# A change to a kernel

A Trainium2 kernel in raw Bass. Each change is traced through the code before it is run; then its result is given, and at the end why.

## The inputs

From the reference program:

~~~python
kernel_name = 'mk_conv_preact_d2_conv_nchw256_r4_310a32'
~~~

The reference program's inputs, by name, type and shape:

~~~text
x: float32 [8, 64, 16, 16]
L0_conv_mask: float32 [8, 1, 32, 32]
L1_conv_weight: float32 [16, 16, 3, 3]
L1_conv_alphas: float32 [1, 16]
L1_conv_betas: float32 [1, 16]
L1_conv_bias: float32 [64]
~~~

## The kernel

This version passes the check below. Parts that the changes do not touch are left out, as marked.

~~~python
from contextlib import ExitStack
import concourse.bass as bass
from concourse import mybir
import numpy as np
N, C, H, W = 8, 64, 16, 16
HW = H * W
UNITS = 2
IPU = 2
G = 8
L = G * G
P = 128
TAPS = 9
R = 4
OC = C // R
BLOCKS = R // 2
GN_EPS = 1e-5
SCALE = 10.0
MASK_SIDE = 32
ROUND = 1.5 * 2.0 ** 23
FILL = {"x": 8, "statistics": 4, "high f of unit 0": 5, "low f of unit 0": 1, "high f of unit 1": 4,
        "low f of unit 1": 3, "sums of unit 0": 2}
F_SCALE = 16.0
Y_SCALE = 16.0
P_SCALE = 256.0
W_SCALE = 256.0
X1_SCALE = F_SCALE * P_SCALE
MIN_NORM2 = (1e-4 * F_SCALE) ** 2
SHIFTS = [(0, 0), (0, 1), (0, -1), (1, 0), (-1, 0), (1, 1), (1, -1), (-1, 1), (-1, -1)]
C_AVG, C_EYE = 0, P
# ... lines 30 to 32 left out
K_DIAG = K_FUSE2 + 3 * P
K_SHIFT = K_DIAG + L
K16_COLS = K_SHIFT + len(SHIFTS) * P
def constants():
# ... lines 37 to 44 left out
    for half in (0, L):
# ... lines 46 to 50 left out
        for n, (s, t) in enumerate(SHIFTS):
            for a in range(G):
                for b in range(G):
                    if 0 <= a - s < G and 0 <= b - t < G:
                        k[half + G * (a - s) + b - t, K_SHIFT + n * P + half + G * a + b] = 1
    return c, k
def build(nc, x, mask, weight, par, c32, k16, out):
    fp32, fp16 = mybir.dt.float32, mybir.dt.float16
    ALU = mybir.AluOpType
    ACT = mybir.ActivationFunctionType
    AX = mybir.AxisListType
    with ExitStack() as ctx:
        def sb(name, *shape, dt=fp32):
            return ctx.enter_context(nc.sbuf_tensor(name, list(shape), dt))
        def sem(name):
            return ctx.enter_context(nc.semaphore(name))
        def per_unit(name, *shape, dt=fp32):
            return [sb(f"{name}{u}", *shape, dt=dt) for u in range(UNITS)]
        xh = per_unit("xh", P, IPU, HW)
        xg = sb("xg", P, UNITS, IPU, HW)
        c_sb = sb("c_sb", P, C32_COLS)
        k_sb = sb("k_sb", P, K16_COLS, dt=fp16)
# ... lines 73 to 90 left out
        class Norm:
            def __init__(self, name):
                self.stats = sb(name + "_stats", P, IPU, 6)
                self.mv = sb(name + "_mv", P, IPU, 2)
                self.mean = sb(name + "_mean", P, IPU)
                self.dif = sb(name + "_dif", P, IPU)
                self.dif2 = sb(name + "_dif2", P, IPU)
                self.var = sb(name + "_var", P, IPU)
                self.ln = sb(name + "_ln", P, IPU)
                self.y0 = sb(name + "_y0", P, IPU)
                self.ya = sb(name + "_ya", P, IPU)
                self.yb = sb(name + "_yb", P, IPU)
                self.rstd = sb(name + "_rstd", P, IPU)
        norm = [[Norm(f"gn{i}{u}") for u in range(UNITS)] for i in range(2)]
        xn = per_unit("xn", P, IPU, L)
        fst = per_unit("fst", P, 3, 2 * IPU, (G + 2) * G, dt=fp16)
        fmv = per_unit("fmv", P, 2 * IPU, 2, (G + 2) ** 2, dt=fp16)
        fq = per_unit("fq", P, IPU, 4, L)
        gdiag = per_unit("gdiag", P, IPU, L)
        n2, n2c, nln, ny0, nya, nyb, rnorm = (per_unit(t, P, IPU) for t in (
            "n2", "n2c", "nln", "ny0", "nya", "nyb", "rnorm"))
        y32 = per_unit("y32", P, IPU, L)
        yh = per_unit("yh", P, IPU, L + 2, dt=fp16)
        yl = per_unit("yl", P, IPU, L + 2, dt=fp16)
        eh = per_unit("eh", P, IPU, (G + 2) * G, dt=fp16)
        el = per_unit("el", P, IPU, (G + 2) * G, dt=fp16)
        z = per_unit("z", P, IPU, L)
        nmax = per_unit("nmax", P, IPU)
        e_sb = per_unit("e_sb", P, IPU, L)
        esum = per_unit("esum", P, IPU)
        erec = per_unit("erec", P, IPU)
        p32 = per_unit("p32", P, IPU, L)
        pst = per_unit("pst", P, 3, 2 * IPU, (G + 2) * G, dt=fp16)
        bh = per_unit("bh", P, IPU, 4, L, dt=fp16)
        bl = per_unit("bl", P, IPU, 4, L, dt=fp16)
        fth = per_unit("fth", P, 4, IPU, C, dt=fp16)
        ftl = per_unit("ftl", P, 4, IPU, C, dt=fp16)
        eye_x1 = sb("eye_x1", P, P)
        x1 = per_unit("x1", P, IPU, HW)
        x1b = per_unit("x1b", P, IPU * HW)
        x2 = per_unit("x2", P, IPU, HW)
        x2h = per_unit("x2h", P, IPU, H + 2, W + 2, dt=fp16)
        x2l = per_unit("x2l", P, IPU, H + 2, W + 2, dt=fp16)
        o_sb = per_unit("o_sb", P, IPU * HW)
        idle = sb("idle", P, 512, dt=fp16)
        bank = [ctx.enter_context(nc.psum_tensor(f"bank{i}", [P, 512], fp32)) for i in range(8)]
        x_in = [sem(f"x_in{u}") for u in range(UNITS)]
        xg_in, c_in, eye_in, k_in, w_in, par_in, mask_in = map(sem, (
            "xg_in", "c_in", "eye_in", "k_in", "w_in", "par_in", "mask_in"))
        stored = [sem(f"stored{u}") for u in range(UNITS)]
        zeros_f, zeros_y, zeros_p, zeros_x2, zeros_w, ones_set = map(sem, (
            "zeros_f", "zeros_y", "zeros_p", "zeros_x2", "zeros_w", "ones_set"))
        idle_set = sem("idle_set")
        pool_step, dve_step, act_step = map(sem, ("pool_step", "dve_step", "act_step"))
        mask_row, mask_bc, keep_ready = map(sem, ("mask_row", "mask_bc", "keep_ready"))
        wden_ready, wrec_ready, walpha_ready = map(sem, ("wden_ready", "wrec_ready", "walpha_ready"))
        wexp_ready, w32_ready, wh_ready, wl_ready = map(sem, ("wexp_ready", "w32_ready", "wh_ready", "wl_ready"))
        moments, groups, var_ready, mean_ready, gn_y0 = map(sem, (
            "moments", "groups", "var_ready", "mean_ready", "gn_y0"))
        xn_ready, fh_center, fl_center, fq_ready = map(sem, ("xn_ready", "fh_center", "fl_center", "fq_ready"))
        f_copied = [[sem(f"f_copied{u}{part}") for part in range(2)] for u in range(UNITS)]
        gram_done, n2_ready, norm_y0, y32_ready, yh_ready, yl_ready = map(sem, (
            "gram_done", "n2_ready", "norm_y0", "y32_ready", "yh_ready", "yl_ready"))
        rnorm_ready = sem("rnorm_ready")
        y1_done, eh_ready, el_ready, y2_done, z_ready, e_ready = map(sem, (
            "y1_done", "eh_ready", "el_ready", "y2_done", "z_ready", "e_ready"))
        p32_ready, ph_center, pl_center = map(sem, ("p32_ready", "ph_center", "pl_center"))
        p_copied = [[sem(f"p_copied{u}{part}") for part in range(2)] for u in range(UNITS)]
        ft_done, fth_ready, ftl_ready, b_done, bh_ready, bl_ready = map(sem, (
            "ft_done", "fth_ready", "ftl_ready", "b_done", "bh_ready", "bl_ready"))
        eye_x1_ready, dec_done, x1_ready, x1b_ready = map(sem, ("eye_x1_ready", "dec_done", "x1_ready", "x1b_ready"))
        x2_ready, x2h_ready, x2l_ready, conv_done, out_ready = map(sem, (
            "x2_ready", "x2h_ready", "x2l_ready", "conv_done", "out_ready"))
        block = ctx.enter_context(nc.Block())
        def half(i):
            return slice(64 * i, 64 * i + 64)
        def rows(ap):
            return ap.rearrange("p i (a b) -> p i a b", b=G)
        def flat(t):
            letters = "abcd"[:len(t.shape) - 1]
            return t[:] if len(letters) == 1 else t[:].rearrange(
                f"p {' '.join(letters)} -> p ({' '.join(letters)})")
        def of(part):
            return slice(IPU * part, IPU * part + IPU)
        def inner(ap):
            side = G + 2
            return ap.rearrange("p i (a b) -> p i a b", b=side)[:, :, 1:side - 1, 1:side - 1]
        u2 = range(UNITS)
        gram_ps = [bank[u][:, 0:IPU * L].rearrange("p (i s) -> p i s", i=IPU) for u in u2]
        y2_ps = gram_ps
# ... lines 181 to 190 left out
        def _(sp):
            xv = x.rearrange("(g u h) c s -> u (h c) g s", u=UNITS, g=2)
            sp.dma_start(xh[0][:, :, :], xv[0]).then_inc(x_in[0], 16)
            sp.dma_start(w_sb[:, :, :], weight).then_inc(w_in, 16)
            sp.dma_start(mask_sb[:, :], mask).then_inc(mask_in, 16)
            sp.dma_start(k_sb[:, :], k16).then_inc(k_in, 16)
            sp.dma_start(c_sb[:, C_EYE:C32_COLS], c32[:, C_EYE:C32_COLS]).then_inc(eye_in, 16)
            xv = x.rearrange("(g i) c s -> g c i s", g=2)
            for g in range(2):
                sp.dma_start(xg[half(g), :, :, :].rearrange("p u h s -> p (u h) s"), xv[g]).then_inc(xg_in, 16)
            ov = out.rearrange("(g u h) c s -> u h g c s", u=UNITS, g=2)
            for u in u2:
                for h in range(IPU):
                    sp.wait_ge(out_ready, IPU * u + h + 1)
                    sp.dma_start(ov[u, h], o_sb[u][:, HW * h:HW * h + HW]).then_inc(stored[u], 16)
            for u in u2:
                sp.wait_ge(stored[u], 32)
        @block.gpsimd
        def _(pool):
            steps = 0
            def link(i):
                nonlocal steps
                i.then_inc(pool_step, 1)
                steps += 1
                pool.wait_ge(pool_step, steps)
            def zero(tiles, done):
                for t in tiles:
                    pool.memset(flat(t).bitcast(fp32), 0.0).then_inc(done, 1)
            zero([idle], idle_set)
            pool.memset(ones[:, :], 1.0).then_inc(ones_set, 1)
            link(pool.memset(mpad[:], 0.0))
            zero(yh + yl + eh + el, zeros_y)
            zero(pst, zeros_p)
            zero([wh, wl], zeros_w)
            pool.wait_ge(mask_in, 16)
            m = mask_sb[:, :].rearrange("p (a r b s) -> p a r b s", a=G, r=4, b=G)
            for s in range(2):
                link(pool.tensor_tensor(mrow[:, :, :, s], m[:, :, 0, :, s], m[:, :, 1, :, s], ALU.add))
            link(pool.tensor_tensor(mcell[:], mrow[:, :, :, 0], mrow[:, :, :, 1], ALU.add))
            link(pool.tensor_scalar(mcell[:], mcell[:], 0.25, ROUND, ALU.mult, ALU.add))
            link(pool.tensor_scalar(mpad[:, 1:G + 1, 1:G + 1], mcell[:], ROUND, 1.0, ALU.subtract, ALU.mult))
            link(pool.tensor_tensor(mh1[:], mpad[:, :, 0:G], mpad[:, :, 1:G + 1], ALU.add))
            link(pool.tensor_tensor(mh2[:], mh1[:], mpad[:, :, 2:G + 2], ALU.add))
            link(pool.tensor_tensor(mv1[:], mh2[:, 0:G, :], mh2[:, 1:G + 1, :], ALU.add))
            link(pool.tensor_tensor(mv2[:], mv1[:], mh2[:, 2:G + 2, :], ALU.add))
            pool.tensor_scalar(mrow1[:, :].rearrange("p (a b) -> p a b", a=G), mv2[:], 0.0, 1.0,
                               ALU.is_equal, ALU.mult).then_inc(mask_row, 1)
            def f_by_parity(u, j):
                for q in range(2):
                    pool.tensor_scalar(
                        fq[u][:, j, 2 * q:2 * q + 2, :].rearrange("p s (a b) -> p s a b", a=G),
                        xh[u][:, j, :].rearrange("p (a r b s) -> p r s a b", a=G, r=2, b=G)[:, q],
                        norm[0][u].mean[:, j:j + 1], norm[0][u].rstd[:, j:j + 1],
                        ALU.subtract, ALU.mult).then_inc(fq_ready, 1)
            pool.wait_ge(xn_ready, 1)
            f_by_parity(0, 0)
            for b in range(BLOCKS):
                pool.wait_ge(wexp_ready, b + 1)
                pool.tensor_scalar(wden[:, b, :], wexp[:, b, :], 1.0, 1.0 / W_SCALE, ALU.add,
                                   ALU.mult).then_inc(wden_ready, 1)
            f_by_parity(0, 1)
            pool.wait_ge(xn_ready, 2)
            for j in range(IPU):
                f_by_parity(1, j)
            zero(x2h + x2l, zeros_x2)
            pool.wait_ge(walpha_ready, BLOCKS)
            for b in range(BLOCKS):
                pool.wait_ge(wrec_ready, 2 * b + 2)
                w3 = lambda t: t[:, b, :].rearrange("p (k o) -> p k o", k=TAPS)
                pool.tensor_tensor(w32[:, :, OC * b:OC * b + OC], w3(walpha), w3(wrec),
                                   ALU.mult).then_inc(w32_ready, 1)
            pool.wait_ge(wh_ready, 4)
            pool.wait_ge(zeros_w, 2)
            pool.wait_ge(zeros_x2, 2 * UNITS)
            for g in range(2):
                for src in range(2):
                    o = BLOCKS * OC * src
                    pool.tensor_tensor(wl[half(g), :, C * g + o:C * g + o + C // 2], w32[half(src), :, :],
                                       wh[half(src), :, C * src + o:C * src + o + C // 2],
                                       ALU.subtract).then_inc(wl_ready, 1)
        @block.scalar
        def _(act):
            act.preload_act_table_set("natural_log_exp_and_others")
            xv = x.rearrange("(g u h) c s -> u (h c) g s", u=UNITS, g=2)
            act.dma_start(c_sb[:, 0:C_EYE], c32[:, 0:C_EYE]).then_inc(c_in, 16)
            act.dma_start(xh[1][:, :, :], xv[1]).then_inc(x_in[1], 16)
            act.dma_start(par_sb[:, :], par).then_inc(par_in, 16)
            steps = 0
            def link(i):
                nonlocal steps
                i.then_inc(act_step, 1)
                steps += 1
                act.wait_ge(act_step, steps)
            def seed(y, v, scratch, scale):
                link(act.activation(scratch[:, :], v[:, :], ACT.Ln, scale=1.0 / scale ** 2))
                return act.activation(y[:, :], scratch[:, :], ACT.Exp, scale=-0.5)
            def gn_seed(i, u):
                n = norm[i][u]
                act.wait_ge(var_ready, UNITS * i + u + 1)
                seed(n.y0, n.var, n.ln, F_SCALE).then_inc(gn_y0, 1)
            def exp_weight(b):
                act.activation(wexp[:, b, :], w_sb[:, :, :].rearrange("p k o -> p (k o)"), ACT.Exp,
                               scale=par_sb[:, BLOCKS + b:BLOCKS + b + 1]).then_inc(wexp_ready, 1)
            def shift_right(t, part):
                return act.activation(rows(t[:, 0, of(part), G:G + L])[:, :, :, 1:G],
                                      rows(t[:, 1, of(part), G:G + L])[:, :, :, 0:G - 1], ACT.Copy)
            def copies_of_f(u, part):
                act.wait_ge((fh_center, fl_center)[part], u + 1)
                shift_right(fst[u], part).then_inc(f_copied[u][part], 1)
                act.activation(inner(fmv[u][half(1), of(part), 1, :]), rows(fst[u][half(1), 1, of(part), G:G + L]),
                               ACT.Copy).then_inc(f_copied[u][part], 1)
            def weight_alpha(b):
                act.activation(walpha[:, b, :], w_sb[:, :, :].rearrange("p k o -> p (k o)"), ACT.Copy,
                               scale=par_sb[:, b:b + 1]).then_inc(walpha_ready, 1)
            def norm_seed(u):
                act.wait_ge(n2_ready, u + 1)
                seed(ny0[u], n2c[u], nln[u], Y_SCALE / F_SCALE).then_inc(norm_y0, 1)
            def high_y1(u):
                act.wait_ge(y1_done, u + 1)
                act.activation(eh[u][:, :, 1:(G + 2) * G - 1], y1_ps[u][:, :, 1:(G + 2) * G - 1],
                               ACT.Copy).then_inc(eh_ready, 1)
            def exp_logits(u):
                act.wait_ge(z_ready, u + 1)
                for i in range(IPU):
                    a = act.activation(e_sb[u][:, i, :], z[u][:, i, :], ACT.Exp, bias=nmax[u][:, i:i + 1],
                                       accum_out=esum[u][:, i:i + 1])
                a.then_inc(e_ready, 1)
            def copies_of_p(u, part):
                act.wait_ge((ph_center, pl_center)[part], u + 1)
                shift_right(pst[u], part).then_inc(p_copied[u][part], 1)
            def high_ft(u):
                act.wait_ge(ft_done, u + 1)
                act.activation(fth[u][:], ft_ps[u], ACT.Copy).then_inc(fth_ready, 1)
            def high_b(u):
                act.wait_ge(b_done, u + 1)
                act.activation(bh[u][:], b_ps[u], ACT.Copy).then_inc(bh_ready, 1)
            def x1_and_bias(u):
                act.wait_ge(x1_ready, 2 * IPU * (u + 1))
                act.activation(x1b[u][:, :], x1[u][:, :, :].rearrange("p i s -> p (i s)"), ACT.Identity,
                               bias=par_sb[:, 2 * BLOCKS:2 * BLOCKS + 1], scale=1.0 / X1_SCALE).then_inc(x1b_ready, 1)
            act.wait_ge(zeros_f, 2 * UNITS)
            gn_seed(0, 0)
            copies_of_f(0, 0)
            copies_of_f(0, 1)
            gn_seed(0, 1)
            act.wait_ge(w_in, 16)
            act.wait_ge(par_in, 16)
            exp_weight(0)
            exp_weight(1)
            copies_of_f(1, 0)
            norm_seed(0)
            copies_of_f(1, 1)
            weight_alpha(0)
            weight_alpha(1)
            act.wait_ge(eye_in, 16)
            act.activation(eye_x1[:], c_sb[:, C_EYE:C_EYE + P], ACT.Copy, scale=X1_SCALE).then_inc(eye_x1_ready, 1)
            act.wait_ge(zeros_y, 4 * UNITS)
            high_y1(0)
            norm_seed(1)
            act.wait_ge(zeros_p, UNITS)
            exp_logits(0)
            copies_of_p(0, 0)
            copies_of_p(0, 1)
            high_y1(1)
            high_ft(0)
# ... lines 356 to 361 left out
            act.wait_ge(zeros_w, 2)
            for g in range(2):
                for src in range(2):
                    o = C * g + BLOCKS * OC * src
                    act.activation(wh[half(g), :, o:o + C // 2], w32[half(src), :, :],
                                   ACT.Copy).then_inc(wh_ready, 1)
            gn_seed(1, 0)
            high_b(1)
            x1_and_bias(0)
            gn_seed(1, 1)
            x1_and_bias(1)
        @block.tensor
        def _(te):
            def gn_groups(i, u):
                te.wait_ge(moments, UNITS * i + u + 1)
                m = norm[i][u].mv[:, :, :].rearrange("p i m -> p (i m)")
                te.matmul(gn_ps[u], c_sb[:, C_AVG:C_AVG + P], m, start=True, stop=True).then_inc(groups, 1)
            def keep_clock(n, ps):
                for _ in range(n):
                    te.matmul(ps, idle[:, 0:P], idle[:, :], start=True, stop=True)
            def gram(u, parts):
                for part_st, part_mv in parts:
                    te.wait_ge(f_copied[u][max(part_st, part_mv)], 4)
                    for k in range(TAPS):
                        for g in range(2):
                            st = fst[u][:, k % 3, IPU * part_st + g, G * (k // 3):G * (k // 3) + L]
                            mv = fmv[u][:, IPU * part_mv + g, :, :].rearrange("p h (a b) -> p h a b", b=G + 2)
                            i = te.matmul(gram_ps[u][half(g), :, :], st,
                                          mv[:, :, k // 3:k // 3 + G, k % 3:k % 3 + G],
                                          start=part_st == part_mv == k == 0, stop=part_st == 1 and k == TAPS - 1)
                return i
            def transpose_f(u, parities):
                te.wait_ge(fq_ready, 2 * IPU * (u + 1))
                for q in parities:
                    for g in range(2):
                        i = te.matmul(ft_ps[u][half(g), q, :, :], fq[u][:, g, q, :],
                                      c_sb[:, C_EYE:C_EYE + P], start=True, stop=True)
                return i
            def fuse1(u, part):
                te.wait_ge((yh_ready, yl_ready)[part], u + 1)
                y = (yh, yl)[part][u]
                for d in range(3):
# ... lines 404 to 409 left out
                    i = te.matmul(y1_ps[u][:, :, G + L:2 * G + L - 1], m, y[:, :, d + 1:d + G],
                                  start=False, stop=last, skip_group_check=True)
                return i
            def fuse2(u, part):
                te.wait_ge((eh_ready, el_ready)[part], u + 1)
                e = (eh, el)[part][u]
                for d in range(3):
                    for h in range(2):
                        i = te.matmul(y2_ps[u][half(h), :, :], e[:, h, G * d:G * d + L],
                                      k_sb[:, K_FUSE2 + d * P:K_FUSE2 + d * P + P],
                                      start=part == d == 0, stop=part == 1 and d == 2)
                return i
            def sum_shifts(u, part, shifts=range(len(SHIFTS))):
                te.wait_ge(p_copied[u][part], 2)
                for n in shifts:
# ... lines 425 to 432 left out
                    for g in range(2):
                        i = te.matmul(b_ps[u][half(g), :, q0:q0 + step * (nq - 1) + 1:step, :],
                                      pst[u][:, 1 - t, IPU * part + g, G * (1 - s):G * (1 - s) + L], sh,
                                      start=part == n == 0, stop=part == 1 and n == len(SHIFTS) - 1)
                return i
            def put_x(u):
                te.wait_ge(eye_x1_ready, 1)
                te.wait_ge(xg_in, 32)
                te.wait_ge(el_ready, u + 1)
                for h in range(IPU):
                    for r in range(2):
                        te.matmul(dec_ps[u][:, h, 2 * r:2 * r + 2, :], eye_x1[:],
                                  xg[:, u, h, :].rearrange("p (a r b s) -> p r s a b", a=G, r=2, b=G)[:, r],
                                  start=h == r == 0, stop=False, skip_group_check=True)
            def deconv_high(u):
                te.wait_ge(fth_ready, u + 1)
                te.wait_ge(ftl_ready, u + 1)
                te.wait_ge(bh_ready, u + 1)
                deconv_part(u, fth[u], bh[u], False)
                deconv_part(u, ftl[u], bh[u], False)
            def deconv_low(u):
                te.wait_ge(bl_ready, u + 1)
                deconv_part(u, fth[u], bl[u], True).then_inc(dec_done, 1)
            def deconv_part(u, ft, b, last):
                for h in range(2):
                    for q in range(4):
                        for g in range(2):
                            i = te.matmul(dec_ps[u][half(g), h, q, :], ft[half(g), q, h, :], b[half(g), h, q, :],
                                          start=False, stop=last, skip_group_check=True)
                return i
            def conv(part, taps=range(TAPS)):
                w, t = ((wh, x2h[0]), (wh, x2l[0]), (wl, x2h[0]))[part]
                for k in taps:
                    i = te.matmul(conv_ps, w[:, k, :], t[:, :, k // 3:k // 3 + H, k % 3:k % 3 + W],
                                  start=part == k == 0, stop=part == 2 and k == TAPS - 1)
                return i
            def conv_image(h):
                for n, (w, t) in enumerate(((wh, x2h[1]), (wh, x2l[1]), (wl, x2h[1]))):
                    if n == 0:
                        te.wait_ge(x2h_ready, IPU + h + 1)
                    if n == 1:
                        te.wait_ge(x2l_ready, 2 + h)
                    for k in range(TAPS):
                        i = te.matmul(conv1_ps[h], w[:, k, :], t[:, h, k // 3:k // 3 + H, k % 3:k % 3 + W],
                                      start=n == k == 0, stop=n == 2 and k == TAPS - 1)
                return i
            te.wait_ge(idle_set, 1)
            keep_clock(FILL["x"], bank[4][:, :])
# ... lines 481 to 486 left out
            keep_clock(FILL["low f of unit 0"], bank[6][:, :])
            gram(0, ((0, 1), (1, 0))).then_inc(gram_done, 1)
            keep_clock(FILL["high f of unit 1"], bank[6][:, :])
            gram(1, ((0, 0),))
# ... lines 491 to 496 left out
            te.wait_ge(mask_row, 1)
            te.wait_ge(mean_ready, UNITS)
            te.matmul(mask_ps, ones[:, :], mrow1[:, :], start=True, stop=True).then_inc(mask_bc, 1)
            gram(1, ((1, 0),)).then_inc(gram_done, 1)
            fuse2(0, 0)
            fuse2(0, 1).then_inc(y2_done, 1)
# ... lines 503 to 530 left out
            conv(1, range(1, TAPS))
            te.wait_ge(wl_ready, 4)
            conv(2).then_inc(conv_done, 1)
            for h in range(IPU):
                conv_image(h).then_inc(conv_done, 1)
        @block.vector
        def _(dve):
            steps = 0
            def link(i):
                nonlocal steps
                i.then_inc(dve_step, 1)
                steps += 1
                dve.wait_ge(dve_step, steps)
            def gn_moments(i, u, src):
                nonlocal steps
                n = norm[i][u]
                for j in range(IPU):
                    dve.bn_stats(n.stats[:, j, :], src[:, j, :]).then_inc(dve_step, 1)
                steps += IPU
                for j in range(IPU):
                    dve.wait_ge(dve_step, steps - IPU + j + 1)
                    a = dve.bn_aggr(n.mv[:, j, :], n.stats[:, j, :])
                a.then_inc(moments, 1)
            def gn_var(i, u, eps):
                n = norm[i][u]
                dve.wait_ge(groups, UNITS * i + u + 1)
                g = gn_ps[u].rearrange("p (i m) -> p i m", m=2)
                link(dve.tensor_tensor(n.dif[:, :], g[:, :, 0], n.mv[:, :, 0], ALU.subtract))
                link(dve.tensor_tensor(n.dif2[:, :], n.dif[:, :], n.dif[:, :], ALU.mult))
                dve.scalar_tensor_tensor(n.var[:, :], n.dif2[:, :], eps, g[:, :, 1],
                                         ALU.add, ALU.add).then_inc(var_ready, 1)
                dve.tensor_copy(n.mean[:, :], g[:, :, 0]).then_inc(mean_ready, 1)
                dve.wait_ge(mean_ready, UNITS * i + u + 1)
            def newton(dst, v, y, a, b, scale):
                link(dve.tensor_tensor(a[:, :], y[:, :], y[:, :], ALU.mult))
                link(dve.scalar_tensor_tensor(b[:, :], a[:, :], -0.5 / scale ** 2, v[:, :], ALU.mult, ALU.mult))
                return dve.scalar_tensor_tensor(dst[:, :], b[:, :], 1.5, y[:, :], ALU.add, ALU.mult)
            def gn_rstd(i, u):
                n = norm[i][u]
                dve.wait_ge(gn_y0, UNITS * i + u + 1)
                link(newton(n.rstd, n.var, n.y0, n.ya, n.yb, F_SCALE))
            def normalise(dst, src, n, j):
                return dve.tensor_scalar(dst, src, n.mean[:, j:j + 1], n.rstd[:, j:j + 1], ALU.subtract, ALU.mult)
            for t in fst + fmv:
                dve.memset(flat(t).bitcast(fp32), 0.0).then_inc(zeros_f, 1)
            def even(u, j):
                return xh[u][:, j, :].rearrange("p (a r b s) -> p a r b s", a=G, r=2, b=G)[:, :, 0, :, 0]
            def shift_left(t, part):
                return dve.tensor_copy(rows(t[:, 2, of(part), G:G + L])[:, :, :, 0:G - 1],
                                       rows(t[:, 1, of(part), G:G + L])[:, :, :, 1:G])
            def copies_of_f(u, part):
                dve.wait_ge((fh_center, fl_center)[part], u + 1)
                shift_left(fst[u], part).then_inc(f_copied[u][part], 1)
                dve.tensor_copy(inner(fmv[u][half(0), of(part), 0, :]),
                                rows(fst[u][half(0), 1, of(part), G:G + L])).then_inc(f_copied[u][part], 1)
            def high_f(u):
                gn_rstd(0, u)
                for j in range(IPU):
                    i = normalise(rows(fst[u][:, 1, 0:IPU, G:G + L])[:, j], even(u, j), norm[0][u], j)
                i.then_inc(fh_center, 1)
                copies_of_f(u, 0)
            def full_f(u):
                for j in range(IPU):
                    i = normalise(xn[u][:, j, :].rearrange("p (a b) -> p a b", a=G), even(u, j), norm[0][u], j)
                i.then_inc(xn_ready, 1)
            def low_f(u):
                dve.wait_ge(xn_ready, u + 1)
                dve.tensor_tensor(fst[u][:, 1, of(1), G:G + L], xn[u][:, :, :], fst[u][:, 1, of(0), G:G + L],
                                  ALU.subtract).then_inc(fl_center, 1)
                copies_of_f(u, 1)
            dve.wait_ge(zeros_f, 2 * UNITS)
            dve.wait_ge(x_in[0], 16)
            gn_moments(0, 0, xh[0])
# ... lines 604 to 611 left out
            def weight_reciprocal(n):
                b, cols = n // 2, slice(n % 2 * TAPS * OC // 2, (n % 2 + 1) * TAPS * OC // 2)
                dve.wait_ge(wden_ready, b + 1)
                dve.reciprocal(wrec[:, b, cols], wden[:, b, cols]).then_inc(wrec_ready, 1)
            inside = slice(1, (G + 2) * G - 1)
            kb = keep_logit[:, :].rearrange("p (i s) -> p i s", i=1).broadcast_to([P, IPU, L])
            def norms(u):
                dve.wait_ge(gram_done, u + 1)
                for j in range(IPU):
                    i = dve.scalar_tensor_tensor(gdiag[u][:, j, :], gram_ps[u][:, j, :], 1.0,
                                                 k_sb[:, K_DIAG:K_DIAG + L], ALU.mult, ALU.mult,
                                                 accum_out=n2[u][:, j:j + 1])
                link(i)
                dve.tensor_scalar(n2c[u][:, :], n2[u][:, :], MIN_NORM2, None, ALU.max).then_inc(n2_ready, 1)
            def inverse_norms(u):
                dve.wait_ge(norm_y0, u + 1)
                newton(rnorm[u], n2c[u], ny0[u], nya[u], nyb[u], Y_SCALE / F_SCALE).then_inc(rnorm_ready, 1)
            def normalise_gram(u):
                dve.wait_ge(rnorm_ready, u + 1)
                r = rnorm[u][:, :].rearrange("p (i s) -> p i s", s=1).broadcast_to([P, IPU, L])
                dve.tensor_tensor(yh[u][:, :, 1:L + 1], gram_ps[u], r, ALU.mult).then_inc(yh_ready, 1)
                dve.tensor_tensor(y32[u][:, :, :], gram_ps[u], r, ALU.mult).then_inc(y32_ready, 1)
            def low_y(u):
                dve.wait_ge(y32_ready, u + 1)
                dve.tensor_tensor(yl[u][:, :, 1:L + 1], y32[u][:, :, :], yh[u][:, :, 1:L + 1],
                                  ALU.subtract).then_inc(yl_ready, 1)
            def low_y1(u):
                dve.wait_ge(eh_ready, u + 1)
                dve.tensor_tensor(el[u][:, :, inside], y1_ps[u][:, :, inside], eh[u][:, :, inside],
                                  ALU.subtract).then_inc(el_ready, 1)
            def logits(u):
                dve.wait_ge(y2_done, u + 1)
                link(dve.tensor_tensor(z[u][:, :, :], y2_ps[u], kb, ALU.mult))
                dve.tensor_reduce(nmax[u][:, :], z[u][:, :, :], AX.X, ALU.max, negate=True).then_inc(z_ready, 1)
            def probabilities(u):
                dve.wait_ge(e_ready, u + 1)
                link(dve.reciprocal(erec[u][:, :], esum[u][:, :]))
                for dst, done in ((pst[u][:, 1, of(0), G:G + L], ph_center), (p32[u][:, :, :], p32_ready)):
                    for j in range(IPU):
                        i = dve.scalar_tensor_tensor(dst[:, j, :], e_sb[u][:, j, :], erec[u][:, j:j + 1],
                                                     keep_prob[:, :], ALU.mult, ALU.mult)
                    i.then_inc(done, 1)
                dve.wait_ge(ph_center, u + 1)
                shift_left(pst[u], 0).then_inc(p_copied[u][0], 1)
            def low_p(u):
                dve.wait_ge(p32_ready, u + 1)
                dve.tensor_tensor(pst[u][:, 1, of(1), G:G + L], p32[u][:, :, :], pst[u][:, 1, of(0), G:G + L],
                                  ALU.subtract).then_inc(pl_center, 1)
                dve.wait_ge(pl_center, u + 1)
                shift_left(pst[u], 1).then_inc(p_copied[u][1], 1)
            def low_ft(u):
                dve.wait_ge(fth_ready, u + 1)
                dve.tensor_tensor(ftl[u][:], ft_ps[u], fth[u][:], ALU.subtract).then_inc(ftl_ready, 1)
            def low_b(u):
                dve.wait_ge(bh_ready, u + 1)
                dve.tensor_tensor(bl[u][:], b_ps[u], bh[u][:], ALU.subtract).then_inc(bl_ready, 1)
            def copy_x1(u, h, r):
                dve.tensor_copy(x1[u][:, h, :].rearrange("p (a r b s) -> p r a b s", a=G, r=2, b=G)[:, r],
                                dec_ps[u][:, h, 2 * r:2 * r + 2, :].rearrange("p s (a b) -> p a b s", a=G)
                                ).then_inc(x1_ready, 1)
            def high_x2(u):
                nonlocal steps
                n = norm[1][u]
                dve.wait_ge(gn_y0, UNITS + u + 1)
                dve.tensor_tensor(n.ya[:, :], n.y0[:, :], n.y0[:, :], ALU.mult).then_inc(dve_step, 1)
                copy_x1(u, 1, 0)
                dve.wait_ge(dve_step, steps + 1)
                dve.scalar_tensor_tensor(n.yb[:, :], n.ya[:, :], -0.5 / F_SCALE ** 2, n.var[:, :],
                                         ALU.mult, ALU.mult).then_inc(dve_step, 1)
                copy_x1(u, 1, 1)
                dve.wait_ge(dve_step, steps + 2)
                steps += 2
                link(dve.scalar_tensor_tensor(n.rstd[:, :], n.yb[:, :], 1.5, n.y0[:, :], ALU.add, ALU.mult))
                dve.wait_ge(zeros_x2, 2 * UNITS)
                dve.wait_ge(x1_ready, 2 * IPU * (u + 1))
                for j in range(IPU):
                    normalise(x2h[u][:, j, 1:H + 1, 1:W + 1], x1[u][:, j, :].rearrange("p (a b) -> p a b", a=H),
                              norm[1][u], j).then_inc(x2h_ready, 1)
            def full_x2(u):
                for j in range(IPU):
                    normalise(x2[u][:, j, :], x1[u][:, j, :], norm[1][u], j).then_inc(x2_ready, 1)
            def low_x2(u, images):
                dve.wait_ge(x2_ready, IPU * u + images.stop)
                dve.tensor_tensor(x2l[u][:, images, 1:H + 1, 1:W + 1],
                                  x2[u][:, images, :].rearrange("p i (a b) -> p i a b", a=H),
                                  x2h[u][:, images, 1:H + 1, 1:W + 1], ALU.subtract).then_inc(x2l_ready, 1)
            dve.wait_ge(k_in, 16)
            dve.wait_ge(zeros_y, 4 * UNITS)
            norms(0)
            full_f(1)
            low_f(1)
            inverse_norms(0)
            normalise_gram(0)
            low_y(0)
            weight_reciprocal(0)
            low_y1(0)
            dve.wait_ge(mask_bc, 1)
            dve.tensor_scalar(keep_logit[:, :], mask_ps, SCALE / Y_SCALE, None, ALU.mult)
            dve.tensor_scalar(keep_prob[:, :], mask_ps, P_SCALE / 4, None, ALU.mult).then_inc(keep_ready, 1)
            norms(1)
            dve.wait_ge(keep_ready, 1)
            logits(0)
            inverse_norms(1)
            normalise_gram(1)
            low_y(1)
            dve.wait_ge(zeros_p, UNITS)
            probabilities(0)
            low_p(0)
            weight_reciprocal(1)
# ... lines 721 to 732 left out
            for r in range(2):
                copy_x1(0, 0, r)
            high_x2(0)
            low_b(1)
# ... lines 737 to 741 left out
            for r in range(2):
                copy_x1(1, 0, r)
            high_x2(1)
            full_x2(1)
            low_x2(1, slice(0, 1))
            low_x2(1, slice(1, 2))
            for n in range(UNITS * IPU):
                u, h = n // IPU, n % IPU
                dve.wait_ge(conv_done, (1, 1, 2, 3)[n])
                dve.wait_ge(x1b_ready, u + 1)
                px = slice(HW * h, HW * h + HW)
                dve.scalar_tensor_tensor(o_sb[u][:, px], (conv_ps[:, px], conv1_ps[h])[u], 1.0 / (F_SCALE * W_SCALE),
                                         x1b[u][:, px], ALU.mult, ALU.add).then_inc(out_ready, 1)
def kernel(**inputs):
    import concourse.bacc as _bacc
# ... lines 757 to 760 left out
    weight = np.tile(a["L1_conv_weight"].transpose(1, 2, 3, 0).reshape(OC, TAPS, OC), (copies, 1, 1))
    grids = [np.repeat(a[k].reshape(2, BLOCKS, R).transpose(0, 2, 1), OC, 1).reshape(P, BLOCKS)
             for k in ("L1_conv_alphas", "L1_conv_betas")]
    par = np.concatenate(grids + [np.tile(a["L1_conv_bias"].reshape(C, 1), (2, 1))], 1)
# ... lines 765 to 774 left out
    args = [nc.dram_tensor(k, v.shape, mybir.dt.from_np(v.dtype), kind="ExternalInput").ap() for k, v in arrays.items()]
    out = nc.dram_tensor("out_dram", (N, C, HW), mybir.dt.float32, kind="ExternalOutput").ap()
    build(nc, *args, out)
    r = _run(nc, [arrays], core_ids=[0])
    return r.results[0]["out_dram"].reshape(N, C, H, W)
~~~

## The check

Each version is built for the chip and then run in the instruction-level simulator with its race detector on. The run must end, and the outputs must be finite and agree with the reference within bounds. A version can fail by a data race, a semaphore race, a deadlock, NaN or inf, wrong values, a read of memory that it has not written, or a refusal by the build. The simulator fills memory that was never written with NaN and refuses most reads of bytes that still belong to an earlier tile.

## Change 1, to the kernel above

~~~diff
--- before.py
+++ after.py
@@ -96,10 +96,6 @@
                 self.dif = sb(name + "_dif", P, IPU)
                 self.dif2 = sb(name + "_dif2", P, IPU)
                 self.var = sb(name + "_var", P, IPU)
-                self.ln = sb(name + "_ln", P, IPU)
-                self.y0 = sb(name + "_y0", P, IPU)
-                self.ya = sb(name + "_ya", P, IPU)
-                self.yb = sb(name + "_yb", P, IPU)
                 self.rstd = sb(name + "_rstd", P, IPU)
         norm = [[Norm(f"gn{i}{u}") for u in range(UNITS)] for i in range(2)]
         xn = per_unit("xn", P, IPU, L)
@@ -107,8 +103,7 @@
         fmv = per_unit("fmv", P, 2 * IPU, 2, (G + 2) ** 2, dt=fp16)
         fq = per_unit("fq", P, IPU, 4, L)
         gdiag = per_unit("gdiag", P, IPU, L)
-        n2, n2c, nln, ny0, nya, nyb, rnorm = (per_unit(t, P, IPU) for t in (
-            "n2", "n2c", "nln", "ny0", "nya", "nyb", "rnorm"))
+        n2, rnorm = (per_unit(t, P, IPU) for t in ("n2", "rnorm"))
         y32 = per_unit("y32", P, IPU, L)
         yh = per_unit("yh", P, IPU, L + 2, dt=fp16)
         yl = per_unit("yl", P, IPU, L + 2, dt=fp16)
@@ -141,16 +136,16 @@
         zeros_f, zeros_y, zeros_p, zeros_x2, zeros_w, ones_set = map(sem, (
             "zeros_f", "zeros_y", "zeros_p", "zeros_x2", "zeros_w", "ones_set"))
         idle_set = sem("idle_set")
-        pool_step, dve_step, act_step = map(sem, ("pool_step", "dve_step", "act_step"))
+        pool_step, dve_step = map(sem, ("pool_step", "dve_step"))
         mask_row, mask_bc, keep_ready = map(sem, ("mask_row", "mask_bc", "keep_ready"))
         wden_ready, wrec_ready, walpha_ready = map(sem, ("wden_ready", "wrec_ready", "walpha_ready"))
         wexp_ready, w32_ready, wh_ready, wl_ready = map(sem, ("wexp_ready", "w32_ready", "wh_ready", "wl_ready"))
-        moments, groups, var_ready, mean_ready, gn_y0 = map(sem, (
-            "moments", "groups", "var_ready", "mean_ready", "gn_y0"))
+        moments, groups, var_ready, mean_ready, rstd_ready = map(sem, (
+            "moments", "groups", "var_ready", "mean_ready", "rstd_ready"))
         xn_ready, fh_center, fl_center, fq_ready = map(sem, ("xn_ready", "fh_center", "fl_center", "fq_ready"))
         f_copied = [[sem(f"f_copied{u}{part}") for part in range(2)] for u in range(UNITS)]
-        gram_done, n2_ready, norm_y0, y32_ready, yh_ready, yl_ready = map(sem, (
-            "gram_done", "n2_ready", "norm_y0", "y32_ready", "yh_ready", "yl_ready"))
+        gram_done, n2_ready, y32_ready, yh_ready, yl_ready = map(sem, (
+            "gram_done", "n2_ready", "y32_ready", "yh_ready", "yl_ready"))
         rnorm_ready = sem("rnorm_ready")
         y1_done, eh_ready, el_ready, y2_done, z_ready, e_ready = map(sem, (
             "y1_done", "eh_ready", "el_ready", "y2_done", "z_ready", "e_ready"))
@@ -216,11 +211,21 @@
             def zero(tiles, done):
                 for t in tiles:
                     pool.memset(flat(t).bitcast(fp32), 0.0).then_inc(done, 1)
+            def gn_rstd(i, u):
+                n = norm[i][u]
+                pool.wait_ge(var_ready, UNITS * i + u + 1)
+                pool.tensor_scalar(n.rstd[:, :], n.var[:, :], 1.0 / F_SCALE ** 2, -0.5, ALU.mult,
+                                   ALU.pow).then_inc(rstd_ready, 1)
+            def inverse_norms(u):
+                pool.wait_ge(n2_ready, u + 1)
+                pool.tensor_scalar(rnorm[u][:, :], n2[u][:, :], MIN_NORM2, -0.5, ALU.max,
+                                   ALU.pow).then_inc(rnorm_ready, 1)
             zero([idle], idle_set)
             pool.memset(ones[:, :], 1.0).then_inc(ones_set, 1)
             link(pool.memset(mpad[:], 0.0))
             zero(yh + yl + eh + el, zeros_y)
             zero(pst, zeros_p)
+            gn_rstd(0, 0)
             zero([wh, wl], zeros_w)
             pool.wait_ge(mask_in, 16)
             m = mask_sb[:, :].rearrange("p (a r b s) -> p a r b s", a=G, r=4, b=G)
@@ -242,8 +247,10 @@
                         xh[u][:, j, :].rearrange("p (a r b s) -> p r s a b", a=G, r=2, b=G)[:, q],
                         norm[0][u].mean[:, j:j + 1], norm[0][u].rstd[:, j:j + 1],
                         ALU.subtract, ALU.mult).then_inc(fq_ready, 1)
+            gn_rstd(0, 1)
             pool.wait_ge(xn_ready, 1)
             f_by_parity(0, 0)
+            inverse_norms(0)
             for b in range(BLOCKS):
                 pool.wait_ge(wexp_ready, b + 1)
                 pool.tensor_scalar(wden[:, b, :], wexp[:, b, :], 1.0, 1.0 / W_SCALE, ALU.add,
@@ -252,6 +259,7 @@
             pool.wait_ge(xn_ready, 2)
             for j in range(IPU):
                 f_by_parity(1, j)
+            inverse_norms(1)
             zero(x2h + x2l, zeros_x2)
             pool.wait_ge(walpha_ready, BLOCKS)
             for b in range(BLOCKS):
@@ -262,12 +270,14 @@
             pool.wait_ge(wh_ready, 4)
             pool.wait_ge(zeros_w, 2)
             pool.wait_ge(zeros_x2, 2 * UNITS)
+            gn_rstd(1, 0)
             for g in range(2):
                 for src in range(2):
                     o = BLOCKS * OC * src
                     pool.tensor_tensor(wl[half(g), :, C * g + o:C * g + o + C // 2], w32[half(src), :, :],
                                        wh[half(src), :, C * src + o:C * src + o + C // 2],
                                        ALU.subtract).then_inc(wl_ready, 1)
+            gn_rstd(1, 1)
         @block.scalar
         def _(act):
             act.preload_act_table_set("natural_log_exp_and_others")
@@ -275,19 +285,6 @@
             act.dma_start(c_sb[:, 0:C_EYE], c32[:, 0:C_EYE]).then_inc(c_in, 16)
             act.dma_start(xh[1][:, :, :], xv[1]).then_inc(x_in[1], 16)
             act.dma_start(par_sb[:, :], par).then_inc(par_in, 16)
-            steps = 0
-            def link(i):
-                nonlocal steps
-                i.then_inc(act_step, 1)
-                steps += 1
-                act.wait_ge(act_step, steps)
-            def seed(y, v, scratch, scale):
-                link(act.activation(scratch[:, :], v[:, :], ACT.Ln, scale=1.0 / scale ** 2))
-                return act.activation(y[:, :], scratch[:, :], ACT.Exp, scale=-0.5)
-            def gn_seed(i, u):
-                n = norm[i][u]
-                act.wait_ge(var_ready, UNITS * i + u + 1)
-                seed(n.y0, n.var, n.ln, F_SCALE).then_inc(gn_y0, 1)
             def exp_weight(b):
                 act.activation(wexp[:, b, :], w_sb[:, :, :].rearrange("p k o -> p (k o)"), ACT.Exp,
                                scale=par_sb[:, BLOCKS + b:BLOCKS + b + 1]).then_inc(wexp_ready, 1)
@@ -302,9 +299,6 @@
             def weight_alpha(b):
                 act.activation(walpha[:, b, :], w_sb[:, :, :].rearrange("p k o -> p (k o)"), ACT.Copy,
                                scale=par_sb[:, b:b + 1]).then_inc(walpha_ready, 1)
-            def norm_seed(u):
-                act.wait_ge(n2_ready, u + 1)
-                seed(ny0[u], n2c[u], nln[u], Y_SCALE / F_SCALE).then_inc(norm_y0, 1)
             def high_y1(u):
                 act.wait_ge(y1_done, u + 1)
                 act.activation(eh[u][:, :, 1:(G + 2) * G - 1], y1_ps[u][:, :, 1:(G + 2) * G - 1],
@@ -329,16 +323,13 @@
                 act.activation(x1b[u][:, :], x1[u][:, :, :].rearrange("p i s -> p (i s)"), ACT.Identity,
                                bias=par_sb[:, 2 * BLOCKS:2 * BLOCKS + 1], scale=1.0 / X1_SCALE).then_inc(x1b_ready, 1)
             act.wait_ge(zeros_f, 2 * UNITS)
-            gn_seed(0, 0)
             copies_of_f(0, 0)
             copies_of_f(0, 1)
-            gn_seed(0, 1)
             act.wait_ge(w_in, 16)
             act.wait_ge(par_in, 16)
             exp_weight(0)
             exp_weight(1)
             copies_of_f(1, 0)
-            norm_seed(0)
             copies_of_f(1, 1)
             weight_alpha(0)
             weight_alpha(1)
@@ -346,7 +337,6 @@
             act.activation(eye_x1[:], c_sb[:, C_EYE:C_EYE + P], ACT.Copy, scale=X1_SCALE).then_inc(eye_x1_ready, 1)
             act.wait_ge(zeros_y, 4 * UNITS)
             high_y1(0)
-            norm_seed(1)
             act.wait_ge(zeros_p, UNITS)
             exp_logits(0)
             copies_of_p(0, 0)
@@ -365,10 +355,8 @@
                     o = C * g + BLOCKS * OC * src
                     act.activation(wh[half(g), :, o:o + C // 2], w32[half(src), :, :],
                                    ACT.Copy).then_inc(wh_ready, 1)
-            gn_seed(1, 0)
             high_b(1)
             x1_and_bias(0)
-            gn_seed(1, 1)
             x1_and_bias(1)
         @block.tensor
         def _(te):
@@ -561,14 +549,8 @@
                                          ALU.add, ALU.add).then_inc(var_ready, 1)
                 dve.tensor_copy(n.mean[:, :], g[:, :, 0]).then_inc(mean_ready, 1)
                 dve.wait_ge(mean_ready, UNITS * i + u + 1)
-            def newton(dst, v, y, a, b, scale):
-                link(dve.tensor_tensor(a[:, :], y[:, :], y[:, :], ALU.mult))
-                link(dve.scalar_tensor_tensor(b[:, :], a[:, :], -0.5 / scale ** 2, v[:, :], ALU.mult, ALU.mult))
-                return dve.scalar_tensor_tensor(dst[:, :], b[:, :], 1.5, y[:, :], ALU.add, ALU.mult)
             def gn_rstd(i, u):
-                n = norm[i][u]
-                dve.wait_ge(gn_y0, UNITS * i + u + 1)
-                link(newton(n.rstd, n.var, n.y0, n.ya, n.yb, F_SCALE))
+                dve.wait_ge(rstd_ready, UNITS * i + u + 1)
             def normalise(dst, src, n, j):
                 return dve.tensor_scalar(dst, src, n.mean[:, j:j + 1], n.rstd[:, j:j + 1], ALU.subtract, ALU.mult)
             for t in fst + fmv:
@@ -621,11 +603,7 @@
                     i = dve.scalar_tensor_tensor(gdiag[u][:, j, :], gram_ps[u][:, j, :], 1.0,
                                                  k_sb[:, K_DIAG:K_DIAG + L], ALU.mult, ALU.mult,
                                                  accum_out=n2[u][:, j:j + 1])
-                link(i)
-                dve.tensor_scalar(n2c[u][:, :], n2[u][:, :], MIN_NORM2, None, ALU.max).then_inc(n2_ready, 1)
-            def inverse_norms(u):
-                dve.wait_ge(norm_y0, u + 1)
-                newton(rnorm[u], n2c[u], ny0[u], nya[u], nyb[u], Y_SCALE / F_SCALE).then_inc(rnorm_ready, 1)
+                i.then_inc(n2_ready, 1)
             def normalise_gram(u):
                 dve.wait_ge(rnorm_ready, u + 1)
                 r = rnorm[u][:, :].rearrange("p (i s) -> p i s", s=1).broadcast_to([P, IPU, L])
@@ -670,18 +648,9 @@
                                 dec_ps[u][:, h, 2 * r:2 * r + 2, :].rearrange("p s (a b) -> p a b s", a=G)
                                 ).then_inc(x1_ready, 1)
             def high_x2(u):
-                nonlocal steps
-                n = norm[1][u]
-                dve.wait_ge(gn_y0, UNITS + u + 1)
-                dve.tensor_tensor(n.ya[:, :], n.y0[:, :], n.y0[:, :], ALU.mult).then_inc(dve_step, 1)
-                copy_x1(u, 1, 0)
-                dve.wait_ge(dve_step, steps + 1)
-                dve.scalar_tensor_tensor(n.yb[:, :], n.ya[:, :], -0.5 / F_SCALE ** 2, n.var[:, :],
-                                         ALU.mult, ALU.mult).then_inc(dve_step, 1)
-                copy_x1(u, 1, 1)
-                dve.wait_ge(dve_step, steps + 2)
-                steps += 2
-                link(dve.scalar_tensor_tensor(n.rstd[:, :], n.yb[:, :], 1.5, n.y0[:, :], ALU.add, ALU.mult))
+                gn_rstd(1, u)
+                for r in range(2):
+                    copy_x1(u, 1, r)
                 dve.wait_ge(zeros_x2, 2 * UNITS)
                 dve.wait_ge(x1_ready, 2 * IPU * (u + 1))
                 for j in range(IPU):
@@ -700,7 +669,6 @@
             norms(0)
             full_f(1)
             low_f(1)
-            inverse_norms(0)
             normalise_gram(0)
             low_y(0)
             weight_reciprocal(0)
@@ -711,7 +679,6 @@
             norms(1)
             dve.wait_ge(keep_ready, 1)
             logits(0)
-            inverse_norms(1)
             normalise_gram(1)
             low_y(1)
             dve.wait_ge(zeros_p, UNITS)
~~~

### Trace

1. The diff, hunk by hunk.
- `Norm` loses `ln`, `y0`, `ya`, `yb`; `n2c`, `nln`, `ny0`, `nya`, `nyb` go; `n2`, `rnorm` stay, [128, 2] fp32 per unit.
- Semaphores `act_step`, `gn_y0`, `norm_y0` go; `rstd_ready` comes.
- Pool gains `gn_rstd(i, u)` (`var` to `rstd`) and `inverse_norms(u)` (`n2` to `rnorm`), called at six places.
- ACT loses `link`, `seed`, `gn_seed`, `norm_seed` and their six calls.
- DVE loses `newton`; its `gn_rstd` becomes a wait; `norms` increments `n2_ready` on the accumulating instruction; its `inverse_norms` calls go.
- `high_x2` becomes `gn_rstd(1, u)` followed by two `copy_x1` calls.

2. Names. Does a printed line still use a removed name? ACT's remaining functions never call `link`. DVE's `link` still uses `dve_step` and is still defined. `high_x2` drops `nonlocal steps` along with its assignments, and `normalise` there takes `norm[1][u]` directly. Printed code leaves no dangling name; the left-out lines 604-611, 721-732, 737-741 and 356-361 cannot be checked.

3. Arithmetic of `rstd`. The old seed is exp(-0.5 ln(var/256)) = 16/sqrt(var). The Newton step y(1.5 - 0.5 y²v/256) has the same fixed point. The new form is (var * 1/256)^-0.5 = 16/sqrt(var). Equal, provided var is positive; `gn_var` still adds eps.

4. Arithmetic of `rnorm`. The old scale is `Y_SCALE / F_SCALE` = 1, so the target is 1/sqrt(max(n2, MIN_NORM2)). The new form is max(n2, MIN_NORM2)^-0.5. MIN_NORM2 is (0.0016)² = 2.56e-6, giving at most 625: finite, and the same value. One function replaces a table seed plus a Newton step, so no precision is lost by design.

5. Legality. Pool reads `var`, `n2` and writes `rstd`, `rnorm`, all `sb` tensors, so the Trainium skill's rule in "PSUM — Partial Sum Buffer" that GpSimd cannot touch PSUM is kept; the PSUM reads stay in DVE's `gn_var` and `norms`. Two-immediate `pool.tensor_scalar` is already used (`mcell`, 0.25, ROUND). `ALU.pow` on Pool is new; the Trainium skill does not say whether it is accepted, and no printed line contradicts it. It remains a residual risk.

6. First read of `rstd` by DVE. Pool waits `var_ready` >= 2i+u+1, a count raised by the instruction that writes `var`; it then raises `rstd_ready` to 1, 2, 3, 4 in call order (0,0), (0,1), (1,0), (1,1). DVE waits 2i+u+1 in `gn_rstd`, matching each. `high_f(u)` and `high_x2(u)` call it before `normalise`. All increments come from one engine, each gated by a later `var_ready` value. A wait for 1 cannot be met by another increment first.

7. Does Pool itself read `rstd` too early? `f_by_parity(0, j)` follows `wait_ge(xn_ready, 1)`; `xn_ready` comes from `full_f(0)`, whose own normalising reads the same `rstd`. That closes it if `high_f(0)`, with its wait, precedes `full_f(0)` in the left-out lines. Unit 1 uses `xn_ready` 2 likewise. Each partition also stays with its own Q7 core.

8. `n2`. Two instructions j = 0, 1 each write a column of `n2`; only the second increments. Is column 0 landed? The skill's "TensorE: Matmul & The Clock Gate" calls DVE strict FIFO, while "VectorE: DVE Perf Modes" warns that DRAIN does not make a same-engine read-after-write safe. Here the reader is another engine behind the later instruction's completion increment, and the earlier instruction sits ahead in the FIFO. The accumulator read that forms the tail of the second is part of what completes. `a.then_inc(moments, 1)` has the same form with a PE reader. No gap is visible.

9. `rnorm`. Pool increments `rnorm_ready` per unit; `normalise_gram(u)` waits u+1 and reads `rnorm[u]`. Units have separate tensors, so no reuse arises.

10. Deadlock, Pool's first part. `gn_rstd(0, 0)` holds `zeros_w` and the mask chain until `var_ready` 1. That needs DVE moments and PE averages; PE has waited on `idle_set`, which Pool raised before. `zeros_y`, `zeros_p` are also queued before. Then the mask chain, `mask_row`, `gn_rstd(0, 1)` for `var_ready` 2. PE waits `mask_row` only after `gram(1, ((0, 0),))`, which itself needs unit 1's statistics. No cycle.

11. `inverse_norms(0)` sits between `f_by_parity(0, 0)` and `wden`. It needs `n2_ready` 1, from `norms(0)`, from `gram_done` 1. Could PE first need `fq_ready` 4, which now comes behind it? `transpose_f(0)` is not among the printed lines before `gram(0, ((0, 1), (1, 0)))`; lines 481-486 are unseen and must hold two `gn_groups` and the first gram, so this is not established as a cycle. DVE's `norms(0)` waits only `k_in`, `zeros_y`, `gram_done`. Its `weight_reciprocal(0)` comes after `normalise_gram(0)`, in agreement with Pool's order.

12. `inverse_norms(1)` needs `norms(1)`: preceded by `low_y1(0)` (ACT `high_y1(0)`, PE y1 of unit 0) and `mask_bc`. ACT before that needs copies of f, `xg`-free weights, `eye_in`, `zeros_y`. None wait for `zeros_x2` or `w32_ready`, the Pool work now behind it. If PE transposes unit 1 there, `fq_ready` 8 comes ahead of the call. Clear.

13. `gn_rstd(1, 0)` follows `wh_ready` 4. ACT formerly issued `gn_seed(1, 0)` after the `wh` copies, so `high_x2(0)` already depended on them. `var_ready` 3 does not need `wl`: the printed `wl_ready` wait is before `conv(2)`, at PE's end. `gn_rstd(1, 1)` follows `wl`, which needs only `wh` and `w32`; unit 1's statistics do not stand behind `conv(2)` either, since `conv_image` needing `x2h` of unit 1 comes after and its groups sit in the earlier left-out part by construction of `x2h_ready`. That placement is inferred, but Pool has issued `wl` by then whichever way.

14. Waits removed from ACT. Does `high_b(1)` lose `var_ready` 3 as cover? It still waits `b_done` 2. `bh` is [128, 2, 4, 64] fp32-sized source, 512 columns, the whole bank, so anything sharing the bank has its bytes overwritten and must be ordered by PE anyway. `x1_and_bias(u)` waits `x1_ready` 4 and 8. `high_y1` and `exp_logits` keep `y1_done`, `z_ready`. `fuse2` overwriting `gram_ps` goes behind `eh_ready`, behind `y1_done`, behind `yl_ready`, behind `y32_ready`: DVE's gram reads are done.

15. DVE counters. `norms` loses one increment with one step; `high_x2` loses three of each. `gn_moments` still waits steps-1, then steps. The two `copy_x1` still bring `x1_ready` to 4 per unit.

16. Weighing. No race, cycle or value change follows from printed lines. The riskiest new access is Pool reading `n2[u]` written by accumulators, closed by `i.then_inc(n2_ready, 1)` with `pool.wait_ge(n2_ready, u + 1)`. What remains is `ALU.pow` on Pool and the unseen PE order. The forecast is a pass.

Verdict before the run: it passes the check (chance of passing: 82 in 100).

### Result

The version was refused by the build.

~~~text
AssertionError: tensor_scalar on nc.gpsimd: op0=mult and op1=pow must each be one of bypass, add, subtract, mult, max, min, is_equal, is_gt, is_ge, is_le, is_lt, the Pool engine's TENSOR_SCALAR op set (neuron-cc: NCC_IXCG966 "Instruction engine check failed (Pool)"; a bit-vector op pair is a Vector-engine-only form there, NCC_IBIR766). not_equal and the bit-vector ops run on nc.vector.tensor_scalar; divide, pow, mod and abs_max on neither engine's tensor_scalar
  line 744, in kernel: build(nc, *args, out)
  line 203, in build: @block.gpsimd
  line 228, in _: gn_rstd(0, 0)
  line 217, in gn_rstd: pool.tensor_scalar(n.rstd[:, :], n.var[:, :], 1.0 / F_SCALE ** 2, -0.5, ALU.mult,
~~~

## Trying a fix

Step 5 left `ALU.pow` on Pool open as legal, and step 16 again as residual risk; that is the fault. The message names `op0=mult and op1=pow` from `gn_rstd(0, 0)` and rules `pow` out of `tensor_scalar` on both engines. The `ALU.max`, `ALU.pow` pair in `inverse_norms` has the same slip, so here both get a seed and a Newton step again.

~~~diff
--- before.py
+++ after.py
@@ -97,4 +97,8 @@
                 self.dif2 = sb(name + "_dif2", P, IPU)
                 self.var = sb(name + "_var", P, IPU)
+                self.ln = sb(name + "_ln", P, IPU)
+                self.y0 = sb(name + "_y0", P, IPU)
+                self.ya = sb(name + "_ya", P, IPU)
+                self.yb = sb(name + "_yb", P, IPU)
                 self.rstd = sb(name + "_rstd", P, IPU)
         norm = [[Norm(f"gn{i}{u}") for u in range(UNITS)] for i in range(2)]
@@ -104,5 +108,6 @@
         fq = per_unit("fq", P, IPU, 4, L)
         gdiag = per_unit("gdiag", P, IPU, L)
-        n2, rnorm = (per_unit(t, P, IPU) for t in ("n2", "rnorm"))
+        n2, n2c, nln, ny0, nya, nyb, rnorm = (per_unit(t, P, IPU) for t in (
+            "n2", "n2c", "nln", "ny0", "nya", "nyb", "rnorm"))
         y32 = per_unit("y32", P, IPU, L)
         yh = per_unit("yh", P, IPU, L + 2, dt=fp16)
@@ -137,5 +142,6 @@
             "zeros_f", "zeros_y", "zeros_p", "zeros_x2", "zeros_w", "ones_set"))
         idle_set = sem("idle_set")
-        pool_step, dve_step = map(sem, ("pool_step", "dve_step"))
+        pool_step, dve_step, act_step = map(sem, ("pool_step", "dve_step", "act_step"))
+        gn_y0, norm_y0, n2c_ready = map(sem, ("gn_y0", "norm_y0", "n2c_ready"))
         mask_row, mask_bc, keep_ready = map(sem, ("mask_row", "mask_bc", "keep_ready"))
         wden_ready, wrec_ready, walpha_ready = map(sem, ("wden_ready", "wrec_ready", "walpha_ready"))
@@ -215,10 +221,17 @@
                 n = norm[i][u]
                 pool.wait_ge(var_ready, UNITS * i + u + 1)
-                pool.tensor_scalar(n.rstd[:, :], n.var[:, :], 1.0 / F_SCALE ** 2, -0.5, ALU.mult,
-                                   ALU.pow).then_inc(rstd_ready, 1)
+                pool.wait_ge(gn_y0, UNITS * i + u + 1)
+                newton(n.rstd, n.var, n.y0, n.ya, n.yb, F_SCALE).then_inc(rstd_ready, 1)
+            def newton(dst, v, y, a, b, scale):
+                link(pool.tensor_tensor(a[:, :], y[:, :], y[:, :], ALU.mult))
+                link(pool.tensor_tensor(b[:, :], a[:, :], v[:, :], ALU.mult))
+                link(pool.tensor_scalar(b[:, :], b[:, :], -0.5 / scale ** 2, 1.5, ALU.mult, ALU.add))
+                return pool.tensor_tensor(dst[:, :], b[:, :], y[:, :], ALU.mult)
             def inverse_norms(u):
                 pool.wait_ge(n2_ready, u + 1)
-                pool.tensor_scalar(rnorm[u][:, :], n2[u][:, :], MIN_NORM2, -0.5, ALU.max,
-                                   ALU.pow).then_inc(rnorm_ready, 1)
+                pool.tensor_scalar(n2c[u][:, :], n2[u][:, :], MIN_NORM2, 1.0, ALU.max,
+                                   ALU.mult).then_inc(n2c_ready, 1)
+                pool.wait_ge(norm_y0, u + 1)
+                newton(rnorm[u], n2c[u], ny0[u], nya[u], nyb[u], Y_SCALE / F_SCALE).then_inc(rnorm_ready, 1)
             zero([idle], idle_set)
             pool.memset(ones[:, :], 1.0).then_inc(ones_set, 1)
@@ -286,4 +299,20 @@
             act.dma_start(xh[1][:, :, :], xv[1]).then_inc(x_in[1], 16)
             act.dma_start(par_sb[:, :], par).then_inc(par_in, 16)
+            steps = 0
+            def link(i):
+                nonlocal steps
+                i.then_inc(act_step, 1)
+                steps += 1
+                act.wait_ge(act_step, steps)
+            def seed(y, v, scratch, scale):
+                link(act.activation(scratch[:, :], v[:, :], ACT.Ln, scale=1.0 / scale ** 2))
+                return act.activation(y[:, :], scratch[:, :], ACT.Exp, scale=-0.5)
+            def gn_seed(i, u):
+                n = norm[i][u]
+                act.wait_ge(var_ready, UNITS * i + u + 1)
+                seed(n.y0, n.var, n.ln, F_SCALE).then_inc(gn_y0, 1)
+            def norm_seed(u):
+                act.wait_ge(n2c_ready, u + 1)
+                seed(ny0[u], n2c[u], nln[u], Y_SCALE / F_SCALE).then_inc(norm_y0, 1)
             def exp_weight(b):
                 act.activation(wexp[:, b, :], w_sb[:, :, :].rearrange("p k o -> p (k o)"), ACT.Exp,
@@ -324,6 +353,8 @@
                                bias=par_sb[:, 2 * BLOCKS:2 * BLOCKS + 1], scale=1.0 / X1_SCALE).then_inc(x1b_ready, 1)
             act.wait_ge(zeros_f, 2 * UNITS)
+            gn_seed(0, 0)
             copies_of_f(0, 0)
             copies_of_f(0, 1)
+            gn_seed(0, 1)
             act.wait_ge(w_in, 16)
             act.wait_ge(par_in, 16)
@@ -331,4 +362,5 @@
             exp_weight(1)
             copies_of_f(1, 0)
+            norm_seed(0)
             copies_of_f(1, 1)
             weight_alpha(0)
@@ -338,4 +370,5 @@
             act.wait_ge(zeros_y, 4 * UNITS)
             high_y1(0)
+            norm_seed(1)
             act.wait_ge(zeros_p, UNITS)
             exp_logits(0)
@@ -356,6 +389,8 @@
                     act.activation(wh[half(g), :, o:o + C // 2], w32[half(src), :, :],
                                    ACT.Copy).then_inc(wh_ready, 1)
+            gn_seed(1, 0)
             high_b(1)
             x1_and_bias(0)
+            gn_seed(1, 1)
             x1_and_bias(1)
         @block.tensor
~~~

No `pow` is left. Pool now finishes `rstd` and `rnorm` with `mult`, `add` and `max` alone, each step of `newton` but the last linked by `pool_step`, from seeds that ACT makes at their former places, so DVE stays free of the chain. The new risk is the longer path from Pool to ACT and back: `inverse_norms` holds back `f_by_parity(0, 1)` and `zeros_x2`. No printed wait closes a cycle there. The left-out PE order is the main remaining doubt, and it weighs little. Chance of passing: 86 in 100.

The patched version failed with a data race.

~~~text
RaceCondition: Serialization hazard (Pool instruction with Q7 core 4 reading SBUF partitions 64-79 then Pool instruction with Q7 core 0 reading SBUF partitions 64-79): the earlier instruction is Pool instruction #68 and engine Pool is only synchronized with Pool instructions through #67 when the current instruction issues; two Q7 cores both reading, or both writing, the same 16 SBUF partitions at the same time can corrupt data and hang the Pool engine (seen on trn2 hardware). Make the Pool engine wait for the earlier instruction's completion before it issues the current one.
Earlier instruction:
I-179 :  PL TensorTensor wait:S[pool_step]>=25 out=[dt.float32@gn10_rstd_set:[[2, 128], [1, 2]]] in=[dt.float32@gn10_yb_set:[[2, 128], [1, 2]], dt.float32@gn10_y0_set:[[2, 128], [1, 2]]] op=AluOpType.mult  update:S[rstd_ready]++1
Current instruction:
[cut]
~~~

### A second try, on top of the first

The refusal of `pow` is gone and the version builds; a second fault of the change, its placement of `gn_rstd(1, 0)` and `gn_rstd(1, 1)` around the `wl` loop, now shows. `gn_rstd(1, 0)` ends in Pool instruction #68, an unlinked multiply over 128 partitions, in which core 4 reads partitions 64-79. The current instruction is cut. The `wl` subtraction follows, and for `src` 1 it reads `w32[half(1)]`; cores are counted from the operand's start, so core 0 reads 64-79. Pool is synchronised only through #67, by the `pool_step` wait for 25. The same slip stands behind the loop, where `gn_rstd(1, 1)` spans 128 partitions after half-sized subtractions. Pool has to wait for `rstd_ready` 3 before the loop and `wl_ready` 4 after it; other printed Pool work does not mix starts unwaited.

~~~diff
--- before.py
+++ after.py
@@ -285,4 +285,5 @@
             pool.wait_ge(zeros_x2, 2 * UNITS)
             gn_rstd(1, 0)
+            pool.wait_ge(rstd_ready, 3)
             for g in range(2):
                 for src in range(2):
@@ -291,4 +292,5 @@
                                        wh[half(src), :, C * src + o:C * src + o + C // 2],
                                        ALU.subtract).then_inc(wl_ready, 1)
+            pool.wait_ge(wl_ready, 4)
             gn_rstd(1, 1)
         @block.scalar
~~~

Pool's third increment of `rstd_ready` comes from #68 itself, so the wait for 3 completes it before any `wl` subtraction issues. The wait for `wl_ready` 4 completes all four subtractions before the last Newton chain. Both counts are raised by Pool instructions already issued, so neither wait can add a cycle. What remains is a later fault in the tail of unit 1 that this race hid, and the left-out lines; neither weighs much. Chance of passing: 90 in 100.

The patched version passed the check.

The run bears out the two waits taken together and the Newton steps on Pool; the patched version was not run on a chip. The patch cures the refusal and the race. It gives up half of the change: ACT again makes every seed, and `inverse_norms` waits for it. DVE stays free of the Newton chain. The wait for `wl_ready` 4 was not tested alone. The first try's doubt about the left-out PE order did not come true.

## Why change 1 failed

The op set of Pool's `tensor_scalar` decides the first fault, and the message is its source. Before the change the inverse roots came from `ACT.Ln` and `ACT.Exp` on ACT and `newton` on DVE, with no such op.

The second rule is that Pool's Q7 cores are counted from an operand's start partition, and the Trainium skill's "GPSIMD Engine Reference" adds that consecutive Pool instructions are no barrier between cores. Before the change, the waits for `wh_ready` 4 and `zeros_x2` 4 finished all full-width work ahead of the `wl` loop, and nothing followed it. For the full-width `w32` products this rests on a wait of ACT for `w32_ready` ahead of its `wh` copies, which must stand in the left-out lines.

On a chip. The build refuses this version, so no program exists and nothing reaches a chip.

The trace in hindsight. Step 5 visited the right line and left it open, noting that "`ALU.pow` on Pool is new". It took the shape of the call as legal because `mcell` already passes two immediates with `ROUND`. That line uses `ALU.mult, ALU.add`, so it supports the form with those ops and tells nothing of `pow`. No printed line of the kernel before the change uses `pow` on any engine. That was a hint, not proof; the op set itself had to be known. Step 16 then ranked the read of `n2[u]` as the riskiest access, although step 5 had found an operation with no support at all.

Step 7 closes with "Each partition also stays with its own Q7 core". That holds between `gn_rstd` and `f_by_parity`, but not between `gn_rstd` and the `wl` loop, whose operands include `half(1)`. Step 13 looked at the placement around that loop for cycles alone, and so passed over the race that the refusal hid. Step 16's "No race, cycle or value change follows from printed lines" is therefore false as to the race: `gn_rstd(1, 0)` over 128 partitions and the `half(src)` operands behind it are all printed.

Step 15's list is short: removing `newton` takes three linked increments from each DVE `gn_rstd` and two from each `inverse_norms`. Its conclusion stands, as each went with its own step.

To carry over. When a change puts an ALU op on an engine's instruction for the first time, check that op against the set for that engine and that instruction form. An existing call of the same form with other ops does not show that the new op is allowed. Different starts alone are no fault: the four `wl` subtractions have operands that start at 0 and at 64 with no wait between them, and each group of 16 partitions still stays with one core.
